# Layer-norm normalisation in the projections phase: work split between VectorE and GpSimd, and its semaphores

A Trainium2 kernel in raw Bass, reviewed for correctness before it was run.

## The reference

~~~python
import numpy as np
import jax
import jax.numpy as jnp
def _softmax(x, axis=-1):
    return jax.nn.softmax(x, axis=axis)
def _gelu(x):
    return jax.nn.gelu(x, approximate=True)
def _silu(x):
    return jax.nn.silu(x)
def _sigmoid(x):
    return jax.nn.sigmoid(x)
def _layernorm(x, axis=-1, eps=1e-05):
    m = jnp.mean(x, axis=axis, keepdims=True)
    v = jnp.var(x, axis=axis, keepdims=True)
    return (x - m) / jnp.sqrt(v + eps)
def _scatter_add(tgt, idx, src, axis=0):
    return tgt.at[idx].add(src)
def _segment_sum(src, seg, n):
    return jax.ops.segment_sum(src, seg, n)
kernel_name = 'mk_xattn_ffn_d1_seqx_r2_27e98e'
def setup_inputs(seed: int=0):
    np.random.seed(seed)
    _w = jnp.asarray
    def _rec_inputs():
        import jax
        import jax.numpy as jnp
        _rk = jax.random.key(seed)
        x = 7.22e-05 + 1 * jax.random.normal(jax.random.fold_in(_rk, 1), (1, 4096, 512), jnp.float32)
        _lenS = 4096 - jax.random.randint(jax.random.fold_in(_rk, 7), (1,), 0, max(1, 4096 // 4) + 1, jnp.int32)
        _lenS2 = 3202 - jax.random.randint(jax.random.fold_in(_rk, 8), (1,), 0, max(1, 3202 // 4) + 1, jnp.int32)
        _ctx_1024P = jax.random.normal(jax.random.fold_in(_rk, 11), (1, 16, 512), jnp.float32)
        _ctx_1024c = jax.random.dirichlet(jax.random.fold_in(_rk, 511), 0.3 * jnp.ones((16,), jnp.float32), (1, 3202))
        _ctx_1024t = jnp.einsum('bsk,bkd->bsd', _ctx_1024c, _ctx_1024P)
        _ctx_1024t = _ctx_1024t * jax.lax.rsqrt(jnp.mean(jnp.square(_ctx_1024t)) + 1e-12) * 0.953939
        ctx_1024 = 4.13588e-05 + 0.999923 * (_ctx_1024t + 0.3 * jax.random.normal(jax.random.fold_in(_rk, 611), (1, 3202, 512), jnp.float32))
        return (x, ctx_1024)
    x, ctx_1024 = _rec_inputs()
    def _L0_xattn_setup():
        import jax, jax.numpy as jnp
        import numpy as np
        from math import sqrt
        D_MODEL = 512
        OUT_D = 512
        N_HEADS = 16
        D_HEAD = D_MODEL // N_HEADS
        def _xavier(key, fan_in, fan_out):
            limit = sqrt(6.0 / (fan_in + fan_out))
            return jax.random.uniform(key, (fan_in, fan_out), jnp.float32, -limit, limit)
        key = jax.random.key(seed)
        ks = jax.random.split(key, 7)
        B, L = (4, 1024)
        queries = jax.random.normal(ks[0], (B, L, D_MODEL), jnp.float32)
        keys = jax.random.normal(ks[1], (B, L, D_MODEL), jnp.float32)
        values = jax.random.normal(ks[2], (B, L, D_MODEL), jnp.float32)
        Wq = _xavier(ks[3], D_MODEL, N_HEADS * D_HEAD)
        Wk = _xavier(ks[4], D_MODEL, N_HEADS * D_HEAD)
        Wv = _xavier(ks[5], D_MODEL, N_HEADS * D_HEAD)
        Wo = _xavier(ks[6], N_HEADS * D_HEAD, OUT_D)
        bq = jnp.zeros((N_HEADS * D_HEAD,), jnp.float32)
        bk = jnp.zeros((N_HEADS * D_HEAD,), jnp.float32)
        bv = jnp.zeros((N_HEADS * D_HEAD,), jnp.float32)
        bo = jnp.zeros((OUT_D,), jnp.float32)
        return {'queries': queries, 'keys': keys, 'values': values, 'Wq': Wq, 'bq': bq, 'Wk': Wk, 'bk': bk, 'Wv': Wv, 'bv': bv, 'Wo': Wo, 'bo': bo}
    _L0_xattn_all = _L0_xattn_setup()
    _L0_xattn_in = {k: v for k, v in _L0_xattn_all.items() if k in ('Wq', 'bq', 'Wk', 'bk', 'Wv', 'bv', 'Wo', 'bo')}
    del _L0_xattn_all
    def _L0_ffn_setup():
        import jax, jax.numpy as jnp
        import numpy as np
        IN_F = 512
        OUT_F = 512
        N_EXPERTS = 8
        TOP_K = 2
        key = jax.random.key(seed)
        ks = jax.random.split(key, 5)
        scale_in = 1.0 / np.sqrt(IN_F)
        x = jax.random.normal(ks[0], (4, 1024, IN_F), dtype=jnp.float32)
        W_experts = jax.random.uniform(ks[1], (N_EXPERTS, OUT_F, IN_F), jnp.float32, -scale_in, scale_in)
        b_experts = jax.random.uniform(ks[2], (N_EXPERTS, OUT_F), jnp.float32, -scale_in, scale_in)
        W_router = jax.random.uniform(ks[3], (N_EXPERTS, IN_F), jnp.float32, -scale_in, scale_in)
        b_router = jax.random.uniform(ks[4], (N_EXPERTS,), jnp.float32, -scale_in, scale_in)
        return {'x': x, 'W_experts': W_experts, 'b_experts': b_experts, 'W_router': W_router, 'b_router': b_router}
    _L0_ffn_all = _L0_ffn_setup()
    _L0_ffn_in = {k: v for k, v in _L0_ffn_all.items() if k in ('W_experts', 'b_experts', 'W_router', 'b_router')}
    del _L0_ffn_all
    return {'x': x, 'ctx_1024': ctx_1024, 'L0_xattn_Wq': _L0_xattn_in['Wq'], 'L0_xattn_bq': _L0_xattn_in['bq'], 'L0_xattn_Wk': _L0_xattn_in['Wk'], 'L0_xattn_bk': _L0_xattn_in['bk'], 'L0_xattn_Wv': _L0_xattn_in['Wv'], 'L0_xattn_bv': _L0_xattn_in['bv'], 'L0_xattn_Wo': _L0_xattn_in['Wo'], 'L0_xattn_bo': _L0_xattn_in['bo'], 'L0_ffn_W_experts': _L0_ffn_in['W_experts'], 'L0_ffn_b_experts': _L0_ffn_in['b_experts'], 'L0_ffn_W_router': _L0_ffn_in['W_router'], 'L0_ffn_b_router': _L0_ffn_in['b_router']}
def reference(x, ctx_1024, L0_xattn_Wq, L0_xattn_bq, L0_xattn_Wk, L0_xattn_bk, L0_xattn_Wv, L0_xattn_bv, L0_xattn_Wo, L0_xattn_bo, L0_ffn_W_experts, L0_ffn_b_experts, L0_ffn_W_router, L0_ffn_b_router):
    import jax
    import jax.numpy as jnp
    def _L0_xattn_ref(queries, keys, values, Wq, bq, Wk, bk, Wv, bv, Wo, bo):
        import jax, jax.numpy as jnp
        import numpy as np
        from math import sqrt
        D_MODEL = 512
        OUT_D = 512
        N_HEADS = 16
        D_HEAD = D_MODEL // N_HEADS
        def _xavier(key, fan_in, fan_out):
            limit = sqrt(6.0 / (fan_in + fan_out))
            return jax.random.uniform(key, (fan_in, fan_out), jnp.float32, -limit, limit)
        B, L, _ = queries.shape
        _, S, _ = keys.shape
        H, E = (N_HEADS, D_HEAD)
        q = (queries @ Wq + bq).reshape(B, L, H, E)
        k = (keys @ Wk + bk).reshape(B, S, H, E)
        v = (values @ Wv + bv).reshape(B, S, H, E)
        scale = 1.0 / sqrt(E)
        scores = jnp.einsum('blhe,bshe->bhls', q, k)
        A = jax.nn.softmax(scale * scores, axis=-1)
        out = jnp.einsum('bhls,bshd->blhd', A, v)
        out = out.transpose(0, 2, 1, 3).reshape(B, L, H * E)
        return out @ Wo + bo
    def _L0_ffn_ref(x, W_experts, b_experts, W_router, b_router):
        import jax, jax.numpy as jnp
        import numpy as np
        IN_F = 512
        OUT_F = 512
        N_EXPERTS = 8
        TOP_K = 2
        router_logits = jnp.einsum('bsd,ed->bse', x, W_router) + b_router
        router_weights = jax.nn.softmax(router_logits, axis=-1)
        if TOP_K < N_EXPERTS:
            topk_w, topk_idx = jax.lax.top_k(router_weights, TOP_K)
            sparse = jnp.zeros_like(router_weights)
            router_weights = jnp.take_along_axis(sparse, topk_idx, axis=-1)
            router_weights = sparse.at[..., :].set(0.0)
            b_idx = jnp.arange(sparse.shape[0])[:, None, None]
            s_idx = jnp.arange(sparse.shape[1])[None, :, None]
            router_weights = sparse.at[b_idx, s_idx, topk_idx].set(topk_w)
        expert_out = jnp.einsum('bsd,eod->bseo', x, W_experts) + b_experts
        return jnp.einsum('bseo,bse->bso', expert_out, router_weights)
    x = x + _L0_xattn_ref(_layernorm(x, axis=-1), ctx_1024, ctx_1024, L0_xattn_Wq, L0_xattn_bq, L0_xattn_Wk, L0_xattn_bk, L0_xattn_Wv, L0_xattn_bv, L0_xattn_Wo, L0_xattn_bo)
    x = x + _L0_ffn_ref(_layernorm(x, axis=-1), L0_ffn_W_experts, L0_ffn_b_experts, L0_ffn_W_router, L0_ffn_b_router)
    return x
_drawn_inputs = setup_inputs
def setup_inputs(seed=0):
    import zlib
    import numpy as np
    out = dict(_drawn_inputs(seed))
    spreads = {'L0_xattn_bq': (0.0, 0.287),
     'L0_xattn_bk': (0.0, 0.8),
     'L0_xattn_bv': (0.0, 0.1),
     'L0_xattn_bo': (0.0, 0.1)}
    factors = {'L0_ffn_b_experts': 8.0}
    for name, (base, spread) in spreads.items():
        noise = np.random.default_rng([zlib.crc32(name.encode()), seed]).standard_normal(out[name].shape)
        drawn = base * np.exp(spread * noise) if base else spread * noise
        out[name] = jnp.asarray(drawn.astype(out[name].dtype))
    for name, factor in factors.items():
        out[name] = (out[name] * factor).astype(out[name].dtype)
    return out
~~~

## The kernel before

This version passed the check below.

Parts that the change does not touch are left out, as marked.

~~~python
from contextlib import ExitStack
import concourse.bass as bass
from concourse import mybir
F32 = mybir.dt.float32
F32R = mybir.dt.float32r
U32 = mybir.dt.uint32
I32 = mybir.dt.int32
ALU = mybir.AluOpType
ACT = mybir.ActivationFunctionType
AX = mybir.AxisListType
ds = bass.ds
P = 128
CH = 512
EPS = 1e-5
HEADS, DH = 16, 32
HG = P // DH
WIDEST = 30.0
SLACK = 1.02
S_RING = 3
P_RING = 6
LAG = 3
SUM_ON_POOL = (1, 4, 7, 10, 13, 16, 19, 22)
SUMS_AT = 1
DIVIDE_AT = 1
PIECE_ENDS = (2, 9, 17)
def build_program(nc, x, ctxT, Wq, bq, Wk, bk, Wv, bv, Wo, bo, WeT, be, WrT, br, out):
    L, D = x.shape
    S = ctxT.shape[1]
    KT = D // P
    NG = HEADS // HG
    NC = L // CH
    NSC = -(-S // CH)
    NT = -(-S // P)
    SP_ = NT * P
    LAST = S - (NT - 1) * P
    NE = br.shape[0]
    SCALE = float(DH) ** -0.5
    TPC = CH // P
    def dram(name, shape, dt):
        return nc.dram_tensor(name, shape, dt, kind="Internal").ap()
# ... lines 41 to 48 left out
    with ctx:
        def sb(name, shape, dt, where=None):
            return (where or ctx).enter_context(nc.sbuf_tensor(name, shape, dt))
        def sem(name):
            return ctx.enter_context(nc.semaphore(name))
        psum = ctx.enter_context(nc.psum_tensor("psum", [P, 8, CH], F32))
# ... lines 55 to 81 left out
def projections(nc, mem, sb0, sem, psum, ident, ident_ready, unbounded, g):
    L, D, S, KT, NG, NC, NSC, NT, LAST, TPC = (g[n] for n in "L D S KT NG NC NSC NT LAST TPC".split())
    x, ctxT, kh_d, kl_d, v_d, qh_d, ql_d, shift_d, SCALE = (g[n] for n in "x ctxT kh_d kl_d v_d qh_d ql_d shift_d SCALE".split())
    last_w = S - (NSC - 1) * CH
    with mem:
# ... lines 87 to 99 left out
        v_sb = [sb(f"v_sb{b}", [P, TPC, D], F32) for b in range(2)]
        xn = [sb(f"xn{b}", [P, TPC, D], F32) for b in range(2)]
        stats = sb("stats", [P, TPC, 6], F32)
        mv = sb("mv", [P, TPC, 2], F32)
        var = sb("var", [P, TPC], F32)
        std = sb("std", [P, TPC], F32)
        rstd = sb("rstd", [P, TPC], F32)
        tmp = sb("tmp", [P, TPC], F32)
        squares = sb("squares", [P, NG, CH], F32R)
# ... lines 109 to 113 left out
        norms = sb("norms", [P, 1], F32)
        widest = sb("widest", [1, 1], F32)
        bound = sb("bound", [1, 1], F32)
        too_wide = sb("too_wide", [1, 1], F32)
        ones_row = sb("ones_row", [1, CH], F32)
        neg_bound = sb("neg_bound", [1, CH], F32R)
        w_in = [sem(f"w_in_{n}") for n in "kvq"]
        bias_in = sem("bias_in")
        w_hi_ready = sem("w_hi_ready")
        w_lo_ready = sem("w_lo_ready")
        wq_lo_ready = sem("wq_lo_ready")
        c_in = [sem(f"c_in{b}") for b in range(2)]
        x_in = [sem(f"x_in{b}") for b in range(2)]
        c_hi = sem("c_hi")
        c_lo = sem("c_lo")
        k_mm = sem("k_mm")
        v_mm = sem("v_mm")
        k_hi = sem("k_hi")
        k_lo = sem("k_lo")
        v_out = sem("v_out")
        k_stored = [sem(f"k_stored{b}") for b in range(2)]
        v_stored = [sem(f"v_stored{b}") for b in range(2)]
        ln_step = sem("ln_step")
        stats_ready = sem("stats_ready")
        stats_passed = sem("stats_passed")
        var_ready = sem("var_ready")
        std_ready = sem("std_ready")
        xn_ready = [sem(f"xn_ready_{n}") for n in ("dve", "pool")]
        normalizing = sem("normalizing")
        x_turned = sem("x_turned")
        x_hi = sem("x_hi")
        x_lo = sem("x_lo")
        q_mm = sem("q_mm")
        q_hi = sem("q_hi")
        q_lo = sem("q_lo")
        q_stored, shift_stored = g["q_stored"], g["shift_stored"]
        selector = sem("selector")
        k_squared = sem("k_squared")
        q_squared = sem("q_squared")
        k_summed = sem("k_summed")
        q_summed = sem("q_summed")
        k_searched = sem("k_searched")
        q_searched = sem("q_searched")
        fold = sem("fold")
        folded = sem("folded")
        norms_turned = sem("norms_turned")
        widest_ready = sem("widest_ready")
        bound_ready = sem("bound_ready")
        neg_ready = sem("neg_bound_ready")
        ctx_v = ctxT.rearrange("(k p) s -> p k s", p=P)
        x_v = x.rearrange("(u p s) d -> p s u d", p=P, s=HEADS)
        per_place = L // HEADS // P
        places = TPC // per_place
        pairs = (NSC - 1) // 2
        assert NSC % 2 == 1 and NC % 2 == 0
        K_SUM_BANK, Q_SUM_BANK = 0, 3
        LN_STEPS = TPC + 5
        with nc.Block() as block:
            @block.sync
            def _(sp):
                def load_ctx(c, b, w):
                    sp.dma_start(raw[b][:, :, 0:w], ctx_v[:, :, ds(c * CH, w)]).then_inc(c_in[b], 16)
                def load_x(c, b):
                    for s in range(places):
                        sp.dma_start(xn[b][:, s * per_place:(s + 1) * per_place, :],
                                     x_v[:, ds(c * places + s, 1), :, :].rearrange("p s u d -> p (s u) d")).then_inc(x_in[b], 16)
                sp.dma_start(w_raw[0][:], g["Wk"].rearrange("(k p) n -> p k n", p=P)).then_inc(w_in[0], 16)
# ... lines 181 to 229 left out
                sp.wait_ge(neg_ready, 1)
                sp.dma_start(shift_d.rearrange("(o g) j (c n) -> o (g j c) n", o=1, n=CH),
                             neg_bound[:].bitcast(F32).rearrange("o (r n) -> o r n", r=1).to_broadcast([1, HG * NG * NC, CH])).then_inc(shift_stored, 16)
                for b in range(2):
                    sp.wait_ge(k_stored[b], 32 * ((NSC + 1 - b) // 2))
                    sp.wait_ge(v_stored[b], 16 * ((NSC + 1 - b) // 2 + (1 - b)))
            @block.gpsimd
            def _(pool):
                pool.memset(ident[:], 0.0).then_inc(ident_ready, 1)
                pool.wait_ge(ident_ready, 1)
                pool.affine_select(out=ident[:], in_=ident[:], compare_op=ALU.not_equal, fill=1.0,
                                   base=0, pattern=[[-1, P]], channel_multiplier=1).then_inc(ident_ready, 1)
                def square(c, b, w, hi, squared, summed):
                    for j in range(NG):
                        pool.wait_ge(hi, c * NG + (j + 1))
                        if j == 0 and summed is not None:
                            pool.wait_ge(*summed)
                        h = o_hi[b][:, j, 0:w].bitcast(F32)
                        pool.tensor_tensor(squares[:, j, 0:w], h, h, ALU.mult).then_inc(squared, 1)
                square(0, 0, CH, k_hi, k_squared, None)
                pool.wait_ge(w_in[2], 16)
                pool.wait_ge(w_hi_ready, 3)
                pool.tensor_tensor(w_lo[2][:], w_raw[2][:], w_hi[2][:].bitcast(F32), ALU.subtract).then_inc(wq_lo_ready, 1)
                with pool.Fori(0, pairs - 1) as i:
                    square(i * 2 + 1, 1, CH, k_hi, k_squared, (k_summed, i * 2 + 1))
                    square(i * 2 + 2, 0, CH, k_hi, k_squared, (k_summed, i * 2 + 2))
                square(NSC - 2, 1, CH, k_hi, k_squared, (k_summed, NSC - 2))
                def normalize(c, b):
                    pool.wait_ge(ln_step, (c + 1) * LN_STEPS)
                    pool.sem_inc(normalizing, 1)
                    for t in range(TPC // 2, TPC):
                        ins = pool.tensor_scalar(xn[b][:, t, :], xn[b][:, t, :], mv[:, t, 0:1], rstd[:, t:t + 1], ALU.subtract, ALU.mult)
                    ins.then_inc(xn_ready[1], 1)
                normalize(0, 0)
                square(NSC - 1, 0, last_w, k_hi, k_squared, (k_summed, NSC - 1))
                normalize(1, 1)
                square(0, 0, CH, q_hi, q_squared, (k_summed, NSC))
                with pool.Fori(0, NC // 2 - 1) as i:
                    normalize(i * 2 + 2, 0)
                    square(i * 2 + 1, 1, CH, q_hi, q_squared, (q_summed, i * 2 + 1))
                    normalize(i * 2 + 3, 1)
                    square(i * 2 + 2, 0, CH, q_hi, q_squared, (q_summed, i * 2 + 2))
                square(NC - 1, 1, CH, q_hi, q_squared, (q_summed, NC - 1))
            @block.scalar
            def _(act):
                act.wait_ge(w_in[0], 16)
                act.activation(w_hi[0][:], w_raw[0][:], ACT.Copy).then_inc(w_hi_ready, 1)
                def ctx_chunk(c, b, i, w):
                    act.wait_ge(c_in[b], 16 * (i + 1))
                    if not (isinstance(c, int) and c == 0):
                        act.wait_ge(v_mm, (c - 1) * TPC)
                    act.activation(a_hi[b][:, :, 0:w], raw[b][:, :, 0:w], ACT.Copy).then_inc(c_hi, 1)
                def k_chunk(c, b, i, w):
                    act.wait_ge(k_stored[b], i * 32)
                    for j in range(NG):
                        act.wait_ge(k_mm, c * NG + (j + 1))
                        act.activation(o_hi[b][:, j, 0:w], psum[:, j, 0:w], ACT.Identity,
                                       bias=bk_col[:, j:j + 1]).then_inc(k_hi, 1)
                ctx_chunk(0, 0, 0, CH)
                act.wait_ge(w_in[1], 16)
                act.activation(w_hi[1][:], w_raw[1][:], ACT.Copy).then_inc(w_hi_ready, 1)
                act.wait_ge(w_in[2], 16)
                act.activation(w_hi[2][:], w_raw[2][:], ACT.Copy).then_inc(w_hi_ready, 1)
                act.wait_ge(bias_in, 48)
                def ctx_pair(i, w_next):
                    k_chunk(i * 2, 0, i, CH)
                    ctx_chunk(i * 2 + 1, 1, i, CH)
                    k_chunk(i * 2 + 1, 1, i, CH)
# ... lines 298 to 334 left out
            def _(dve):
                def w_low(n):
                    dve.wait_ge(w_hi_ready, n + 1)
                    dve.tensor_tensor(w_lo[n][:], w_raw[n][:], w_hi[n][:].bitcast(F32), ALU.subtract).then_inc(w_lo_ready, 1)
                def ctx_low(c, b, w):
                    dve.wait_ge(c_hi, c + 1)
                    dve.tensor_tensor(a_lo[b][:, :, 0:w], raw[b][:, :, 0:w], a_hi[b][:, :, 0:w].bitcast(F32),
                                      ALU.subtract).then_inc(c_lo, 1)
                def k_low(c, b, w):
                    for j in range(NG):
                        dve.wait_ge(k_hi, c * NG + (j + 1))
                        dve.scalar_tensor_tensor(out=o_lo[b][:, j, 0:w], in0=psum[:, j, 0:w], scalar=bk_col[:, j:j + 1],
                                                 in1=o_hi[b][:, j, 0:w].bitcast(F32), op0=ALU.add, op1=ALU.subtract).then_inc(k_lo, 1)
                def v_chunk(c, b, i, w):
                    dve.wait_ge(v_stored[b], i * 16)
# ... lines 350 to 360 left out
                dve.memset(of_head[:].bitcast(F32), 0.0).then_inc(selector, 1)
                dve.memset(ones_row[:], 1.0).then_inc(selector, 1)
                dve.wait_ge(selector, 1)
                for j in range(NG):
                    for h in range(HG):
                        dve.memset(of_head[h * DH:(h + 1) * DH, j, HG * j + h:HG * j + h + 1].bitcast(F32), 1.0).then_inc(selector, 1)
                w_low(1)
                dve.wait_ge(bias_in, 48)
                def ctx_pair(i, w_next):
                    k_low(i * 2, 0, CH)
                    ctx_low(i * 2 + 1, 1, CH)
                    v_chunk(i * 2, 0, i, CH)
                    k_low(i * 2 + 1, 1, CH)
                    ctx_low(i * 2 + 2, 0, w_next)
                    v_chunk(i * 2 + 1, 1, i, CH)
                with dve.Fori(0, pairs - 1) as i:
                    ctx_pair(i, CH)
                ctx_pair(pairs - 1, last_w)
                def ln(c, b, i):
                    base = c * LN_STEPS
                    n = [0]
                    def step(ins, wait=True):
                        n[0] += 1
                        ins.then_inc(ln_step, 1)
                        if wait:
                            dve.wait_ge(ln_step, base + n[0])
                    dve.wait_ge(x_in[b], (16 * places) * (i + 1))
                    if not (isinstance(c, int) and c == 0):
                        dve.wait_ge(xn_ready[1], c)
                    for t in range(TPC):
                        ins = dve.bn_stats(stats[:, t, :], xn[b][:, t, :])
                    ins.then_inc(stats_ready, 1)
                    dve.wait_ge(stats_ready, c + 1)
                    dve.sem_inc(stats_passed, 1)
                    for t in range(TPC):
                        step(dve.bn_aggr(mv[:, t, :], stats[:, t, :]), t == TPC - 1)
                    dve.tensor_scalar(var[:], mv[:, :, 1], EPS, None, ALU.add).then_inc(var_ready, 1)
                    dve.wait_ge(std_ready, c + 1)
                    step(dve.reciprocal(rstd[:], std[:]))
                    step(dve.tensor_tensor(tmp[:], rstd[:], rstd[:], ALU.mult))
                    step(dve.tensor_tensor(tmp[:], tmp[:], var[:], ALU.mult))
                    step(dve.tensor_scalar(tmp[:], tmp[:], -0.5, 1.5, ALU.mult, ALU.add))
                    step(dve.tensor_tensor(rstd[:], rstd[:], tmp[:], ALU.mult))
                    assert n[0] == LN_STEPS
                    for t in range(TPC // 2):
                        ins = dve.tensor_scalar(xn[b][:, t, :], xn[b][:, t, :], mv[:, t, 0:1], rstd[:, t:t + 1],
                                                ALU.subtract, ALU.mult)
                    ins.then_inc(xn_ready[0], 1)
                def x_low(c, b):
                    for k in range(KT):
                        dve.wait_ge(x_hi, c * KT + (k + 1))
                        dve.tensor_tensor(a_lo[b][:, k, :], psum[:, k, :], a_hi[b][:, k, :].bitcast(F32),
                                          ALU.subtract).then_inc(x_lo, 1)
                def q_low(c, b):
                    for j in range(NG):
                        dve.wait_ge(q_hi, c * NG + (j + 1))
                        dve.scalar_tensor_tensor(out=o_lo[b][:, j, :], in0=psum[:, 4 + j, :], scalar=bq_col[:, j:j + 1],
                                                 in1=o_hi[b][:, j, :].bitcast(F32), op0=ALU.add, op1=ALU.subtract).then_inc(q_lo, 1)
                def q_search(c):
                    search(q_norms, c, Q_SUM_BANK, CH, q_summed, q_searched)
                ln(0, 0, 0)
                k_low(NSC - 1, 0, last_w)
                v_chunk(NSC - 1, 0, pairs, last_w)
                x_low(0, 0)
                ln(1, 1, 0)
                x_low(1, 1)
                q_low(0, 0)
                with dve.Fori(0, NC // 2 - 1) as i:
                    ln(i * 2 + 2, 0, i + 1)
                    q_search(i * 2)
                    x_low(i * 2 + 2, 0)
                    q_low(i * 2 + 1, 1)
                    ln(i * 2 + 3, 1, i + 1)
                    q_search(i * 2 + 1)
                    x_low(i * 2 + 3, 1)
# ... lines 436 to 443 left out
                dve.wait_ge(fold, 2)
                dve.tensor_tensor(norms[:], k_norm[:], q_norm[:], ALU.mult).then_inc(folded, 1)
                dve.wait_ge(norms_turned, 1)
                dve.tensor_reduce(widest[:], psum[0:1, K_SUM_BANK, 0:P], AX.X, ALU.max).then_inc(widest_ready, 1)
                dve.wait_ge(bound_ready, 1)
                dve.tensor_scalar(neg_bound[:], ones_row[:], bound[:], -1.0, ALU.mult, ALU.mult).then_inc(neg_ready, 1)
                dve.tensor_scalar(too_wide[:], bound[:], WIDEST / SCALE, None, ALU.is_le).then_inc(fold, 1)
                dve.wait_ge(fold, 3)
                dve.tensor_scalar(too_wide[:], too_wide[:], -1.0, 1.0, ALU.mult, ALU.add).then_inc(fold, 1)
                dve.wait_ge(fold, 4)
                dve.tensor_copy(unbounded[:], too_wide[:]).then_inc(fold, 1)
                dve.wait_ge(fold, 5)
            @block.tensor
            def _(pe):
# ... lines 458 to 467 left out
                def k_products(c, b, w):
                    if not (isinstance(c, int) and c == 0):
                        pe.wait_ge(k_searched, c)
                    pe.wait_ge(c_hi, c + 1)
# ... lines 472 to 475 left out
                                 [lambda k, A=A: A[b][:, k, 0:w] for A in (a_hi, a_lo)]).then_inc(k_mm, 1)
                def v_products(c, b, w):
                    pe.wait_ge(v_out, c * TPC)
                    for t in range(-(-w // P)):
                        products(4 + t, P, D, [lambda k, A=A: A[b][:, k, t * P:(t + 1) * P] for A in (a_hi, a_lo)],
                                 [lambda k, W=W: W[1][:, k, :] for W in (w_hi, w_lo)]).then_inc(v_mm, 1)
                        if t == min(1, w // P - 1):
                            pe.wait_ge(k_lo, c * NG + 1)
                            sum_squares(c, K_SUM_BANK, w, k_squared, k_summed)
                pe.wait_ge(w_hi_ready, 1)
                pe.wait_ge(w_lo_ready, 1)
                k_products(0, 0, CH)
                pe.wait_ge(w_hi_ready, 2)
                pe.wait_ge(w_lo_ready, 2)
                pe.wait_ge(selector, 2 + HEADS)
                def ctx_pair(i, w_next):
                    v_products(i * 2, 0, CH)
                    k_products(i * 2 + 1, 1, CH)
                    v_products(i * 2 + 1, 1, CH)
                    k_products(i * 2 + 2, 0, w_next)
                with pe.Fori(0, pairs - 1) as i:
                    ctx_pair(i, CH)
                ctx_pair(pairs - 1, last_w)
                v_products(NSC - 1, 0, last_w)
                def turn(c, b):
                    if not (isinstance(c, int) and c < 2):
                        pe.wait_ge(q_searched, c - 1)
                    for half in xn_ready:
                        pe.wait_ge(half, c + 1)
                    pe.wait_ge(x_lo, c * KT)
                    for k in range(KT):
                        for t in range(TPC):
                            mm = pe.transpose(psum[:, k, t * P:(t + 1) * P], xn[b][:, t, k * P:(k + 1) * P], ident[:])
                        mm.then_inc(x_turned, 1)
                def q_products(c, b, js):
                    pe.wait_ge(x_hi, (c + 1) * KT)
                    pe.wait_ge(x_lo, (c + 1) * KT)
                    pe.wait_ge(q_lo, c * NG)
                    for j in js:
                        products(4 + j, P, CH, [lambda k, W=W: W[2][:, k, j * P:(j + 1) * P] for W in (w_hi, w_lo)],
                                 [lambda k, A=A: A[b][:, k, :] for A in (a_hi, a_lo)]).then_inc(q_mm, 1)
                pe.wait_ge(ident_ready, 2)
                pe.wait_ge(k_lo, NSC * NG)
                pe.wait_ge(k_searched, NSC)
                turn(0, 0)
                pe.wait_ge(v_out, (NSC - 1) * TPC + last_w // P + 1)
                pe.wait_ge(w_hi_ready, 3)
                pe.wait_ge(wq_lo_ready, 1)
                half = NG // 2
                def q_chunk(c, b):
                    q_products(c, b, range(half))
                    if not (isinstance(c, int) and c == 0):
                        sum_squares(c - 1, Q_SUM_BANK, CH, q_squared, q_summed)
                    if not (isinstance(c, int) and c == NC - 1):
                        turn(c + 1, 1 - b)
                    q_products(c, b, range(half, NG))
                q_chunk(0, 0)
                with pe.Fori(0, NC // 2 - 1) as i:
# ... lines 534 to 540 left out
def attention(nc, mem, sb0, sem, psum, unbounded, g):
    S, SP_, NG, NC, NT, LAST, SCALE, D = (g[n] for n in "S SP_ NG NC NT LAST SCALE D".split())
    kh_d, kl_d, v_d, qh_d, ql_d, shift_d, o_d = (g[n] for n in "kh_d kl_d v_d qh_d ql_d shift_d o_d".split())
    NIT = NG * NC
    NP = 2 * NT
    ROWS = 3 * DH
    FILLS = 3
    SH = ROWS
    O_BANK, SUM_BANK = 6, 7
    TPC = CH // P
    with mem:
# ... lines 552 to 568 left out
        K_PIECES = len(pieces)
# ... lines 570 to 610 left out
        on_pool = list(SUM_ON_POOL)
        on_dve = [t for t in range(NT) if t not in on_pool] + [None]
        adds, pool_adds = len(on_dve) - 1, len(on_pool) - 1
        add_of = {t: max(n, 1) for n, t in enumerate(on_dve)}
# ... lines 615 to 618 left out
        with nc.Block() as block:
            @block.gpsimd
            def _(pool):
# ... lines 622 to 624 left out
                def step(it):
                    for k, t in enumerate(on_pool[1:]):
                        if k == pool_adds // 2 and isinstance(it, int):
                            pool.wait_ge(wo_hi_ready, 2)
                            pool.tensor_tensor(wo_lo[:], wo_raw[:], wo_hi[:].bitcast(F32), ALU.subtract).then_inc(wo_lo_ready, 1)
                            pool.tensor_tensor(wr_lo[:], wr_raw[:], wr_hi[:].bitcast(F32), ALU.subtract).then_inc(wo_lo_ready, 1)
                        pool.wait_ge(exp_done, it * NP + (2 * t + 2))
                        if k == 0:
# ... lines 633 to 642 left out
            def _(sp):
# ... lines 644 to 660 left out
                def queries(it, b):
                    load_q(sp, b, it, q_in[b])
                    if isinstance(it, int) and it == 0:
                        stored()
                    sp.dma_start(q_st[SH:SH + 1, b, :, :].bitcast(F32),
                                 shift_d.rearrange("(o h) j l -> o h (j l)", o=1)[:, :, ds(it * CH, CH)]).then_inc(q_in[b], 16)
                def keys(j, before, n):
                    a, m = pieces[n]
                    if before is not None:
                        sp.wait_ge(s_ready, before * NP + 2 * (a + m))
                    load_k(sp, j, a * P, min((a + m) * P, S) - a * P, k_in[n])
                def values(j, before, n):
                    a, m = pieces[n]
                    if before is not None:
                        sp.wait_ge(pv_done, before * NT + (a + m))
                    full = m - (n == K_PIECES - 1)
# ... lines 677 to 707 left out
                def group(j, last):
# ... lines 709 to 711 left out
                    step(j, NC - 2, 0, False)
                    step(j, NC - 1, 1, not last, not last)
                with sp.Fori(0, NG - 1) as j:
                    group(j, False)
# ... lines 716 to 720 left out
            def _(act):
                act.preload_act_table(ACT.Exp)
                def step(it):
                    first = isinstance(it, int)
                    for n in range(NP):
                        t, half = divmod(n, 2)
                        if first and n == NP // 3:
                            act.wait_ge(wo_in, 32)
                            act.activation(wo_hi[:], wo_raw[:], ACT.Copy).then_inc(wo_hi_ready, 1)
                            act.activation(wr_hi[:], wr_raw[:], ACT.Copy).then_inc(wo_hi_ready, 1)
                        act.wait_ge(s_ready, it * NP + (n + 1))
                        if half == 0:
                            ago, u = before(p_slot, t)
                            if not (first and ago):
                                act.wait_ge(pv_done, (it + ago) * NT + (u + 1))
                                if u in add_of:
                                    act.wait_ge(added, (it + ago) * adds + add_of[u])
                                if u in pool_add_of:
                                    act.wait_ge(pool_added, (it + ago) * pool_adds + pool_add_of[u])
                        nc.scalar.activation(probs[:, p_slot[t], 2 * half:2 * half + 2, :],
                                             psum[:, 2 * s_slot[n]:2 * s_slot[n] + 2, :], ACT.Exp, scale=SCALE).then_inc(exp_done, 1)
                step(0)
# ... lines 743 to 745 left out
            def _(dve):
# ... lines 747 to 750 left out
                with dve.If(dve.value_load(unbounded[0:1, 0:1], min_val=0, max_val=1) == 1):
                    with dve.Fori(0, NIT) as it:
                        k = 0
                        for t in range(TPC):
                            for h in range(HG):
                                for half in range(2):
                                    k += 1
                                    dve.wait_ge(ma_mm, it * (TPC * HG * 2) + k)
                                    w = 4 * CH if half == 0 else S - 4 * CH
                                    dve.tensor_reduce(mx[:, t, h, half:half + 1],
                                                      psum[:, 4 * half:8, :].rearrange("p b n -> p (b n)")[:, 0:w], AX.X, ALU.max).then_inc(ma_max, 1)
                        dve.wait_ge(ma_max, (it + 1) * (TPC * HG * 2))
                        dve.tensor_tensor(mxx[:], mx[:, :, :, 0].rearrange("p t h -> p h t"), mx[:, :, :, 1].rearrange("p t h -> p h t"),
                                          ALU.max).then_inc(ma_fold, 1)
                        dve.wait_ge(ma_fold, it + 1)
                        dve.wait_ge(ma_stored, it * (HG * 16))
                        dve.tensor_scalar(neg[:], mxx[:], -1.0, None, ALU.mult).then_inc(ma_neg, 1)
                def add(it, b, k):
                    t = on_dve[k + 1]
# ... lines 770 to 779 left out
                    if k == 0:
                        if not (isinstance(it, int) and it < 2):
                            dve.wait_ge(sums_ready, it - 1)
                        a = probs[:, p_slot[on_dve[0]]]
# ... lines 784 to 787 left out
                    if t is None:
                        dve.wait_ge(added, (it + 1) * adds)
                        dve.sem_inc(pool_taken, 1)
                def fetch(it):
                    dve.wait_ge(pv_done, (it + 1) * NT)
                    dve.wait_ge(o_stored, it * 16)
                    nc.vector.tensor_copy(o_sb[:], psum[:, O_BANK, :]).then_inc(o_left, 1)
                def divide(it):
# ... lines 796 to 798 left out
                    dve.wait_ge(inverted, it + 1)
                    nc.vector.tensor_tensor(o_sb[:], o_sb[:], recip[:], ALU.mult).then_inc(o_final, 1)
                def step(it, b):
                    for k in range(adds):
                        add(it, b, k)
                        if k == DIVIDE_AT and not (isinstance(it, int) and it == 0):
                            divide(it - 1)
                    fetch(it)
# ... lines 807 to 814 left out
            def _(pe):
                with pe.If(pe.value_load(unbounded[0:1, 0:1], min_val=0, max_val=1) == 1):
                    with pe.Fori(0, NG) as j:
                        with pe.Fori(0, NC) as c:
# ... lines 819 to 822 left out
                            for t in range(TPC):
                                for h in range(HG):
                                    for half in range(2):
                                        if k >= 2:
                                            pe.wait_ge(ma_max, it * (TPC * HG * 2) + (k - 1))
                                        elif k == 0:
                                            pe.wait_ge(ma_max, it * (TPC * HG * 2))
                                        k += 1
                                        for b in range(4 * half, min(4 * half + 4, -(-S // CH))):
                                            w = min(CH, S - b * CH)
                                            mm = pe.matmul(psum[:, b, 0:w], q_st[0:ROWS, 0, h, t * P:(t + 1) * P],
                                                           k_st[0:ROWS, h, b * CH:b * CH + w], start=True, stop=True)
                                        mm.then_inc(ma_mm, 1)
                def scores(it, b, i_of, t, first=False):
                    if t == 0:
                        pe.wait_ge(q_in[b], (i_of + 1) * 64)
                    if t in piece_of:
                        pe.wait_ge(k_in[piece_of[t]], (i_of // (NC // 2) + 1) * 48)
                        if first:
                            pe.wait_ge(rows_filled[piece_of[t]], 2)
                    for half in range(2):
                        n = 2 * t + half
                        ago, m = before(s_slot, n)
                        if not (first and ago):
                            pe.wait_ge(exp_done, (it + ago) * NP + (m + 1))
                        for h in (2 * half, 2 * half + 1):
                            mm = nc.tensor.matmul(psum[:, 2 * s_slot[n] + h % 2, :], k_st[:, h, t * P:(t + 1) * P],
                                                  q_st[:, b, h, :], start=True, stop=True)
# ... lines 851 to 870 left out
                def step(it, b, i, i_next):
                    first = isinstance(it, int) and it == 0
                    for t in range(NT):
                        if t + LAG < NT:
                            scores(it, b, i, t + LAG, first)
                        elif i_next is not None:
                            scores(it + 1, 1 - b, i_next, t + LAG - NT)
                        weigh(it, i, t)
# ... lines 879 to 888 left out
def experts(nc, mem, sb0, sem, psum, ident, g):
    L, D, KT, NG, NE = (g[n] for n in "L D KT NG NE".split())
# ... lines 891 to 893 left out
    NTL = L // P
    assert NTL == 2 * HEADS
    ROUND = 4
    WO_BANK, T_BANK, R_BANK, B_BANK = 4, 5, 6, 7
    with mem:
# ... lines 899 to 902 left out
        LANDINGS = 3
# ... lines 904 to 958 left out
        CHAIN = 12
# ... lines 960 to 967 left out
        with nc.Block() as block:
# ... lines 969 to 992 left out
            def _(pool):
                pool.iota(number[:], [[1, NE]], base=0, channel_multiplier=0, allow_small_or_imprecise_dtypes=True).then_inc(numbered, 1)
                pool.wait_ge(small_in, 48)
                def inputs(i, b, h):
# ... lines 997 to 1000 left out
                    pool.wait_ge(att_hi, i + 1)
                    pool.tensor_tensor(o_lo[b][:], o_raw[b][:], o_hi[b][:].bitcast(F32), ALU.subtract).then_inc(att_lo, 1)
                inputs(0, 0, 0)
                inputs(1, 1, 0)
                for e in range(1, NE, 2):
                    pool.wait_ge(hi_ready, e + 1)
                    pool.tensor_tensor(we_lo[:, :, e, :], we_raw[e % LANDINGS][:], we_hi[:, :, e, :].bitcast(F32),
                                       ALU.subtract).then_inc(lo_ready[1], 1)
                with pool.Fori(1, NTL // 2) as h:
                    for b in range(2):
# ... lines 1011 to 1054 left out
            def _(dve):
                def before_turn(i, b, n):
                    def step(ins):
                        n[0] += 1
                        ins.then_inc(chain, 1)
                        dve.wait_ge(chain, i * CHAIN + n[0])
                    dve.wait_ge(wo_mm, i + 1)
# ... lines 1062 to 1067 left out
                    step(dve.bn_aggr(mv[:], stats[:]))
                    dve.tensor_scalar(var[:], mv[:, 1:2], EPS, None, ALU.add).then_inc(var_ready, 1)
                    dve.wait_ge(std_ready, i + 1)
                    step(dve.reciprocal(rstd[:], std[:]))
# ... lines 1072 to 1074 left out
                    step(dve.tensor_tensor(rstd[:], rstd[:], tmp[:], ALU.mult))
                    dve.tensor_scalar(yn[:], y[b][:], mv[:, 0:1], rstd[:], ALU.subtract, ALU.mult).then_inc(yn_ready, 1)
                def after_turn(i, b):
                    dve.wait_ge(yh_done, i + 1)
                    dve.tensor_tensor(y_lo[b][:], psum[:, T_BANK, :].rearrange("p (k n) -> p k n", k=KT),
                                      y_hi[b][:].bitcast(F32), ALU.subtract).then_inc(yl_done, 1)
                def route(i, b, n):
                    def step(ins):
                        n[0] += 1
                        ins.then_inc(chain, 1)
                        dve.wait_ge(chain, i * CHAIN + n[0])
                    dve.wait_ge(r_mm, i + 1)
# ... lines 1087 to 1089 left out
                    step(dve.max(top[:], logits[:]))
                    dve.tensor_scalar(neg_top[:], top[:, 0:1], -1.0, None, ALU.mult).then_inc(neg_ready, 1)
                    step(dve.max_index(top_at[:], top[:], logits[:]))
                    step(dve.tensor_copy(top_at_f[:], top_at[:, 0:2]))
# ... lines 1094 to 1102 left out
                    dve.scalar_tensor_tensor(out=w[b][:], in0=ex[:], scalar=inv[:], in1=chosen[:],
                                             op0=ALU.mult, op1=ALU.mult).then_inc(w_ready, 1)
                def copy_wT(i):
                    dve.wait_ge(w_turned, i + 1)
# ... lines 1107 to 1111 left out
                def mix(i, b, es):
                    for e in es:
# ... lines 1114 to 1118 left out
                        dve.scalar_tensor_tensor(out=acc[b][:], in0=psum[:, e % ROUND, :], scalar=w[b][:, e:e + 1],
                                                 in1=acc[b][:], op0=ALU.mult, op1=ALU.add).then_inc(mixed, 1)
                def expert_lo(e):
                    dve.wait_ge(hi_ready, e + 1)
                    dve.tensor_tensor(we_lo[:, :, e, :], we_raw[e % LANDINGS][:], we_hi[:, :, e, :].bitcast(F32),
                                      ALU.subtract).then_inc(lo_ready[0], 1)
                dve.wait_ge(small_in, 48)
                dve.wait_ge(numbered, 1)
# ... lines 1127 to 1222 left out
_DRAM = ["x", "ctxT", "Wq", "bq", "Wk", "bk", "Wv", "bv", "Wo", "bo", "WeT", "be", "WrT", "br"]
def kernel(x, ctx_1024, L0_xattn_Wq, L0_xattn_bq, L0_xattn_Wk, L0_xattn_bk, L0_xattn_Wv, L0_xattn_bv,
# ... lines 1225 to 1239 left out
    for name, a in zip(_DRAM, laid_out):
        a = np.ascontiguousarray(a)
        arrays[f"in_{name}"] = a
        aps.append(nc.dram_tensor(f"in_{name}", a.shape, mybir.dt.from_np(a.dtype), kind="ExternalInput").ap())
    out = nc.dram_tensor("out", x.shape, F32, kind="ExternalOutput").ap()
# ... lines 1245 to 1248 left out
~~~

## The change

The projections phase normalises each 512-row chunk of x in place in `xn[b]` before TensorE transposes it. Until now VectorE scaled two of the four row blocks and GpSimd the other two, with one ready semaphore for each engine. This version gives all four blocks to VectorE, leaves GpSimd with the squares for the norm bound, and reduces the handshake to a single `xn_ready` that TensorE awaits once per chunk. The arithmetic per block stays the same.

~~~diff
--- before.py
+++ after.py
@@ -137,10 +137,9 @@
         stats_ready = sem("stats_ready")
         stats_passed = sem("stats_passed")
         var_ready = sem("var_ready")
         std_ready = sem("std_ready")
-        xn_ready = [sem(f"xn_ready_{n}") for n in ("dve", "pool")]
-        normalizing = sem("normalizing")
+        xn_ready = sem("xn_ready")
         x_turned = sem("x_turned")
         x_hi = sem("x_hi")
         x_lo = sem("x_lo")
         q_mm = sem("q_mm")
@@ -253,22 +252,12 @@
                 with pool.Fori(0, pairs - 1) as i:
                     square(i * 2 + 1, 1, CH, k_hi, k_squared, (k_summed, i * 2 + 1))
                     square(i * 2 + 2, 0, CH, k_hi, k_squared, (k_summed, i * 2 + 2))
                 square(NSC - 2, 1, CH, k_hi, k_squared, (k_summed, NSC - 2))
-                def normalize(c, b):
-                    pool.wait_ge(ln_step, (c + 1) * LN_STEPS)
-                    pool.sem_inc(normalizing, 1)
-                    for t in range(TPC // 2, TPC):
-                        ins = pool.tensor_scalar(xn[b][:, t, :], xn[b][:, t, :], mv[:, t, 0:1], rstd[:, t:t + 1], ALU.subtract, ALU.mult)
-                    ins.then_inc(xn_ready[1], 1)
-                normalize(0, 0)
                 square(NSC - 1, 0, last_w, k_hi, k_squared, (k_summed, NSC - 1))
-                normalize(1, 1)
                 square(0, 0, CH, q_hi, q_squared, (k_summed, NSC))
                 with pool.Fori(0, NC // 2 - 1) as i:
-                    normalize(i * 2 + 2, 0)
                     square(i * 2 + 1, 1, CH, q_hi, q_squared, (q_summed, i * 2 + 1))
-                    normalize(i * 2 + 3, 1)
                     square(i * 2 + 2, 0, CH, q_hi, q_squared, (q_summed, i * 2 + 2))
                 square(NC - 1, 1, CH, q_hi, q_squared, (q_summed, NC - 1))
             @block.scalar
             def _(act):
@@ -384,10 +373,8 @@
                         ins.then_inc(ln_step, 1)
                         if wait:
                             dve.wait_ge(ln_step, base + n[0])
                     dve.wait_ge(x_in[b], (16 * places) * (i + 1))
-                    if not (isinstance(c, int) and c == 0):
-                        dve.wait_ge(xn_ready[1], c)
                     for t in range(TPC):
                         ins = dve.bn_stats(stats[:, t, :], xn[b][:, t, :])
                     ins.then_inc(stats_ready, 1)
                     dve.wait_ge(stats_ready, c + 1)
@@ -401,12 +388,12 @@
                     step(dve.tensor_tensor(tmp[:], tmp[:], var[:], ALU.mult))
                     step(dve.tensor_scalar(tmp[:], tmp[:], -0.5, 1.5, ALU.mult, ALU.add))
                     step(dve.tensor_tensor(rstd[:], rstd[:], tmp[:], ALU.mult))
                     assert n[0] == LN_STEPS
-                    for t in range(TPC // 2):
+                    for t in range(TPC):
                         ins = dve.tensor_scalar(xn[b][:, t, :], xn[b][:, t, :], mv[:, t, 0:1], rstd[:, t:t + 1],
                                                 ALU.subtract, ALU.mult)
-                    ins.then_inc(xn_ready[0], 1)
+                    ins.then_inc(xn_ready, 1)
                 def x_low(c, b):
                     for k in range(KT):
                         dve.wait_ge(x_hi, c * KT + (k + 1))
                         dve.tensor_tensor(a_lo[b][:, k, :], psum[:, k, :], a_hi[b][:, k, :].bitcast(F32),
@@ -499,10 +486,9 @@
                 v_products(NSC - 1, 0, last_w)
                 def turn(c, b):
                     if not (isinstance(c, int) and c < 2):
                         pe.wait_ge(q_searched, c - 1)
-                    for half in xn_ready:
-                        pe.wait_ge(half, c + 1)
+                    pe.wait_ge(xn_ready, c + 1)
                     pe.wait_ge(x_lo, c * KT)
                     for k in range(KT):
                         for t in range(TPC):
                             mm = pe.transpose(psum[:, k, t * P:(t + 1) * P], xn[b][:, t, k * P:(k + 1) * P], ident[:])
~~~

## The check

The check is the build for the chip, then a run in the instruction-level simulator with its race detector on. The run must end, and the outputs must be finite and agree with the reference within bounds. The ways it can end:

A. it passes
B. a data race: two accesses to the same memory (SBUF, PSUM or DRAM) that nothing orders, a PSUM bank conflict among them
C. a semaphore race: a wait that different increments can meet, or an increment or clear that is not ordered with a wait and can change what the wait sees
D. deadlock or hang: instructions wait on each other for ever, whether the build finds the cycle, the simulator stops, or the run times out
E. NaN or inf turns up in an output or on the way
F. wrong values: finite, but they differ from the reference by more than the check allows
G. a read of memory that was never written or still holds another tile's data, or an access out of bounds
H. the build refuses the kernel: no space, an operand or instruction that the hardware rules do not allow, or a check of the builder such as low-precision accumulation
I. the chip stops the program with an error

## The review, before the run

Sizes: L=4096, so `NC` = 8, `TPC` = 4 and `NG` = 4. `NSC` is 7.

**Counts on `xn_ready`.** VectorE increments it once per `ln`, on the last of four `tensor_scalar` instructions. The calls are `ln(0)`, `ln(1)` and three loop trips of two, giving 8. TensorE waits `pe.wait_ge(xn_ready, c + 1)` in `turn(0)`, in `turn(1)` from `q_chunk(0)`, then for c = 2 to 7. The largest wait is 8. One in-order engine does all the increments, so no other increment can meet the wait.

**`xn[b]`.** The DMA writes it, and `x_in[b]` at 32·(i+1) covers both transfers of a chunk. `bn_stats` reads all four blocks and `stats_ready` is awaited before the in-place writes. TensorE reads after `xn_ready`; the last instruction's increment covers the earlier three, as the old two-block version already relied on. The reload should hang on `x_turned` in lines not shown. That chain still covers every access, since TensorE cannot transpose before VectorE finishes.

**`mv`, `rstd`, `var`, `tmp`.** The deleted `dve.wait_ge(xn_ready[1], c)` kept VectorE from overwriting `mv` and `rstd` while GpSimd read them. GpSimd no longer reads either. The remaining normalising readers are VectorE's own `tensor_scalar` instructions, and the next `bn_aggr` comes after a wait on a later VectorE instruction, `dve.wait_ge(stats_ready, c + 1)`. Blocks 0 and 1 had this same protection before.

The Trainium skill's VectorE page warns that a same-engine read after a write needs a semaphore. The final `rstd` step waits on `ln_step` and so does the last `bn_aggr`, so all four reads are covered. `LN_STEPS` = 9 still matches 4 aggregates plus 5 steps.

**Orderings that passed through GpSimd's normalise.**
- `squares`: GpSimd rewrites it only after `summed` (`k_summed` at NSC for q chunk 0, then `q_summed` at c). TensorE reads it after `squared`. Neither used `ln_step`.
- `o_hi[b]`: GpSimd reads it and ScalarE overwrites it. For q chunk c ≥ 2, `q_mm` follows `turn(c)`, which waits `q_searched` ≥ c−1. That means chunk c−2 was searched, hence summed, hence squared. For chunks 0 and 1, TensorE waits `pe.wait_ge(k_searched, NSC)` before `turn(0)`, so the last k squares are done.
- `ident` and `w_lo[2]` keep `ident_ready` and `wq_lo_ready`.

**PSUM.** `turn` rewrites banks 0 to 3 after `x_lo` ≥ c·KT and the search of bank 3. Neither wait changed. No bank gains a new user.

**Deadlock.** GpSimd and VectorE only lose waits. VectorE does the extra work where it already did half, before TensorE's matching wait. The trip `ln(2)`, `q_search(0)`, `x_low(2)` needs `q_summed` ≥ 1. That needs q chunk 0 squared, and GpSimd now gets there without stopping in `normalize`. The GpSimd square counts are unchanged: 7 k chunks and 8 q chunks.

**Operands and numerics.** The fp32 `tensor_scalar` is the instruction VectorE already used on blocks 0 and 1, over the same 128 partitions and with the same scalars. Blocks 2 and 3 get the same subtract and multiply. Two semaphores are freed.

**Least trusted place.** `normalizing` is removed and `xn_ready` is no longer a list. A leftover `normalizing` or `xn_ready[...]` in the omitted sync or ScalarE lines would stop the build. All visible uses were changed: declarations, GpSimd, `ln` and `turn`. No visible line waits on `normalizing`. The similar marker `stats_passed` is untouched. The omitted code plausibly deals with `x_turned`, `var_ready` and stores, none of which need these names.

Chances: A 88, B 4, C 2, D 2, E 0.5, F 1, G 0.5, H 2, I 0.

Forecast: A

## The result

The version passed the check.

## Why

The version passed, so the points below explain how it holds. No run isolates any single one of them.

**Statistics.** `mv` and `rstd` are rewritten in place for every chunk. The earlier version had a reader on another engine, and `dve.wait_ge(xn_ready[1], c)` ordered VectorE's rewrite directly after GpSimd's reads. That reader is gone. All four normalising readers are now VectorE `tensor_scalar` instructions, followed in program order by the next chunk's `bn_stats`. The first write to `mv` in that chunk comes after `dve.wait_ge(stats_ready, c + 1)`, a wait on an instruction later than the readers. Blocks 0 and 1 already rested on this. Had a block stayed on GpSimd, dropping that wait alone would have left `mv` and `rstd` to a longer path: the old `turn` waited for both halves, and VectorE runs `x_low` for chunk c−1, which waits `x_hi`, before `ln(c)` (not run; the ScalarE part of that path is in lines left out). Dropping TensorE's wait for GpSimd's half as well would have exposed `mv`, `rstd` and `xn[b]` to a race (not run).

**Read after write on one engine.** The Trainium skill's VectorE page says program order alone does not make a `[P,1]` statistic safe to read as the next instruction's scalar. Here the last `bn_aggr` and the final `rstd` step each increment `ln_step` and are awaited. `LN_STEPS` is 4 + 5 = 9. The per-chunk base `c * LN_STEPS` and `assert n[0] == LN_STEPS` still fit, because the normalising instructions never counted as steps.

**The merged semaphore.** `ins.then_inc(xn_ready, 1)` sits after the loop, so it belongs to the last of four instructions. There are eight increments: `ln(0)`, `ln(1)`, and three trips of two. The largest wait, in `turn` for chunk 7, is `pe.wait_ge(xn_ready, c + 1)` = 8. Moving the increment inside the block loop would have given four per chunk and let `turn(1)` start before chunk 1 was normalised (not run). Keeping `range(TPC // 2)` would have left blocks 2 and 3 unnormalised, a case of finite wrong values (not run).

**Orderings GpSimd used to carry.** GpSimd's remaining work per chunk is the squares. Each `square` waits for its `hi` count and, where given, for `summed` before it rewrites `squares`. For `o_hi[b]`, `turn(c)` with c ≥ 2 waits `pe.wait_ge(q_searched, c - 1)`, so chunk c−2 has been squared and summed before chunk c is multiplied. Before the first turn, `pe.wait_ge(k_searched, NSC)` covers the k chunks. None of this passed through `ln_step` or `normalizing`.

**Progress.** GpSimd and VectorE only lose waits. VectorE's `q_search(0)` needs chunk 0's sum. TensorE issues that sum in `q_chunk(1)`, after `q_products` for half of chunk 1. Those products need `x_low(1)` and `q_low(0)`, both of which VectorE runs before its loop. The square counts are unchanged: 1 + 4 + 1 + 1 = 7 for k and 1 + 6 + 1 = 8 for q.

**Names.** The pass shows that no executed line still uses `normalizing` or subscripts `xn_ready`.

**Not settled.** The reload of `xn[b]` and ScalarE's q path stand in lines left out. The pass shows that they work, not which waits do it. No timing is shown, so whether the change made the kernel faster or slower is open.

## On a chip

The increment of `xn_ready` is attached only to the fourth `tensor_scalar`, and the reuse of `mv` rests on waits that begin with the increment of its last normalising reader or of a later VectorE instruction; both rely on earlier VectorE instructions having finished, and no chip run is shown. Speed is also open: the Trainium skill's SBUF page says that VectorE and GpSimd share a port pair which a VectorE instruction in a 2-port mode locks for its whole duration, and the simulator's pass says nothing of that cost.

## The review in hindsight

The forecast was right. The deciding step was asking what the deleted wait had protected: "GpSimd no longer reads either." That reduces the question to same-engine reuse, and the review then found the existing precedent, "Blocks 0 and 1 had this same protection before."

The second useful step was listing orderings that might have passed through GpSimd's `normalize` by accident, namely `squares` and `o_hi[b]`, and finding a separate wait for each. It counted the eight increments over the loop trips instead of assuming they matched.

The doubt about leftover names was fair, since parts were left out, and the pass closed it. One small gap is in the deadlock paragraph. It says that `q_search(0)` needs chunk 0 squared, but stops before TensorE's part. The sum is issued inside `q_chunk(1)`, so `x_low(1)` and `q_low(0)` also have to precede `q_search(0)`. They do, so the conclusion stands.

## What to carry to other kernels

When work moves from two engines to one, list the readers that each deleted wait protected, and find what now orders each remaining reader before the next write, on the surviving engine too. Then check whether the removed code's waits also ordered unrelated buffers by chance, and find the line that orders each of those now. Recount the merged semaphore over prologue and loop trips, and see that its increment sits on the last instruction of the enlarged group. Moving work onto one engine does not remove the need for a wait between a statistic's write and its use as the next instruction's scalar.
